# A change to a kernel

A Trainium2 kernel in raw Bass. Each change is traced through the code before it is run; then its result is given, and at the end why.

## The inputs

The reference program's inputs, by name, type and shape:

~~~text
L0_attn_x: float32 [8, 512, 256]
L0_attn_norm_w: float32 [256]
L0_attn_norm_b: float32 [256]
L0_attn_in_w: float32 [256, 1024]
L0_attn_in_b: float32 [1024]
L0_attn_conv_w: float32 [512, 4]
L0_attn_conv_b: float32 [512]
L0_attn_bc_w: float32 [512, 32]
L0_attn_bc_b: float32 [32]
L0_attn_dtr_w: float32 [512, 16]
L0_attn_dtr_b: float32 [16]
L0_attn_dt_w: float32 [16, 512]
L0_attn_dt_b: float32 [512]
L0_attn_out_w: float32 [512, 256]
L0_attn_out_b: float32 [256]
L0_ffn_wqkv: float32 [2, 256, 1536]
L0_ffn_q_scale: float32 [2, 64]
L0_ffn_k_scale: float32 [2, 64]
L0_ffn_wo: float32 [2, 512, 256]
L0_ffn_ln_g: float32 [2, 256]
L0_ffn_ln_b: float32 [2, 256]
L0_ffn_w1: float32 [2, 256, 1364]
L0_ffn_b1: float32 [2, 1364]
L0_ffn_w2: float32 [2, 682, 256]
L0_ffn_b2: float32 [2, 256]
L1_attn_Wq: float32 [256, 1024]
L1_attn_Wk: float32 [256, 1024]
L1_attn_Wv: float32 [256, 1024]
L1_attn_Wf: float32 [256, 1024]
L1_attn_Wb: float32 [256, 16]
L1_attn_A_log: float32 [16]
L1_attn_dt_bias: float32 [1024]
L1_attn_Wg: float32 [256, 1024]
L1_attn_bg: float32 [1024]
L1_attn_Wo: float32 [1024, 256]
L1_attn_norm_w: float32 [64]
L1_ffn_W1: float32 [1024, 256]
L1_ffn_W2: float32 [256, 1024]
L1_ffn_ln_g: float32 [256]
L1_ffn_ln_b: float32 [256]
L1_ffn_router_W: float32 [128, 256]
L1_ffn_router_b: float32 [128]
L1_ffn_raw_U: float32 [128, 256]
L1_ffn_raw_V: float32 [128, 256]
L1_ffn_gamma: float32 [1, 1, 256]
~~~

## The kernel

This version passes the check below. Parts that the changes do not touch are left out, as marked.

~~~python
from contextlib import ExitStack
import numpy as np
import concourse.bass as bass
from concourse import mybir
F32 = mybir.dt.float32
BF16 = mybir.dt.bfloat16
ACT = mybir.ActivationFunctionType
ALU = mybir.AluOpType
AX = mybir.AxisListType.X
P = 128
B, L, H = 8, 512, 256
NT = L // P
# ... lines 13 to 15 left out
INNER, NS, CONV, DTR = 512, 16, 4, 16
IC = INNER // P
DEPTH, NH, DH, WIN = 2, 8, 64, 128
FI = NH * DH
FC = FI // P
HID = int(H * 4 * 2 / 3)
UC = -(-HID // P)
LAST = HID - (UC - 1) * P
QK_SCALE = 8.0
LH, LD = 16, 64
KD = LH * LD
KC = KD // P
NB, FF, TOPK, TAU, UNIT_EPS = 128, 1024, 8, 10.0, 1e-6
FFC = FF // P
def shape_constants():
    half = np.arange(0, DH, 2, dtype=np.float32)
# ... lines 32 to 46 left out
    after = (i[None, :] > i[:, None]).astype(np.float32)
# ... lines 48 to 59 left out
class Banks:
    def __init__(self, products, banks, filled, emptied):
        self.banks, self.filled_sem, self.emptied_sem = banks, filled, emptied
        self.place, self.by, self.nth, count = {}, [], [], {}
        for i, (key, engine) in enumerate(products):
# ... lines 65 to 71 left out
    def claim(self, pe, key):
        before = self.place[key] - len(self.banks)
        if before >= 0:
            pe.wait_ge(self.emptied_sem[self.by[before]], self.nth[before])
        return self.bank(key)
    def filled(self, eng, key):
        eng.wait_ge(self.filled_sem, self.place[key] + 1)
        return self.bank(key)
    def emptied(self, eng, key):
        i = self.place[key]
        eng.wait_ge(self.emptied_sem[self.by[i]], self.nth[i])
class Chain:
    def __init__(self, eng, sem):
        self.eng, self.sem, self.count = eng, sem, 0
# ... lines 86 to 89 left out
def split3(ap, n):
    return ap.rearrange("p (a b) -> p a b", a=n)
def spread(column, shape):
    return column.unsqueeze(2).to_broadcast(shape)
def end_of_turn(eng, arrived, go):
    eng.drain().then_inc(arrived, 1)
    eng.wait_ge(go, 1)
    eng.sem_clear(go)
# ... lines 98 to 105 stand in the diff
    return [4 * (p // 2) + 2 * i + p % 2 for i in range(2)]
def block_products():
    out = [(("hT", 0, t), "act") for t in range(NT)]
    out += [(("q", 0, 0), "dve"), (("k", 0, 0), "dve"), (("v", 0, 0), "act")]
    for l in range(DEPTH):
        out += [(("qT", l, 0), "act"), (("kT", l, 0), "act")]
# ... lines 112 to 121 stand in the diff
        for f in range(UC):
            out += [(("gate", l, f), "act"), (("up", l, f), "dve")]
        if l + 1 < DEPTH:
# ... lines 125 to 129 left out
            out += [(("down", l, t), "dve") for t in range(NT)]
    return out
# ... lines 132 to 138 stand in the diff
    return out + [(("ssm", i), "dve") for i in range(NT // 2)]
def stage_one(nc, w, mid, consts):
    with ExitStack() as ctx:
        def sb(name, shape, dt=F32):
            return ctx.enter_context(nc.sbuf_tensor("one_" + name, shape, dt))
        turn_sems = []
        def sem(name, per_turn=True):
            s = ctx.enter_context(nc.semaphore("one_" + name))
            if per_turn:
                turn_sems.append(s)
            return s
        ps = ctx.enter_context(nc.psum_tensor("one_ps", [P, 8, 512], F32))
        ident = sb("ident", [P, P])[:]
# ... lines 152 to 159 stand in the diff
        wqkv = sb("wqkv", [P, DEPTH, HC, 3 * FI])
        wo = sb("wo", [P, DEPTH, FC, H])
        w1 = sb("w1", [P, DEPTH, HC, 2 * HID])
        w2 = sb("w2", [P, DEPTH, UC, H])
        col = sb("col", [P, 64])
        cols, at = {}, 0
        for name, n in (("norm_w", HC), ("norm_b", HC), ("in_b", 2 * IC), ("conv_b", IC), ("dt_b", IC),
                        ("ln_g", DEPTH * HC), ("ln_b", DEPTH * HC), ("b1", DEPTH * 2 * UC)):
# ... lines 168 to 175 stand in the diff
        one = sb("one", [P, 1])
        zeros = sb("zeros", [1, P])
        zero_row = zeros[0:1, :]
        xf = sb("xf", [P, NT, H])
        xs = sb("xs", [P, NT, H])
# ... lines 181 to 197 stand in the diff
        var = sb("var", [P, NT])
        rstd = sb("rstd", [P, NT])
# ... lines 200 to 207 stand in the diff
        dt = sb("dt", [P, IC, L])
        bcr = sb("bcr", [NS, 3, L])
        rounded = bcr[:, 2, :].bitcast(BF16).rearrange("p (i t) -> p i t", i=2)
        left = scratch[0:NS]
        bc3 = sb("bc3", [64 + NS, 2, L], BF16)
        pick3 = sb("pick3", [64 + NS, NS], BF16)
# ... lines 214 to 222 left out
        FB = Banks(block_products(), [ps[:, i, :] for i in range(5)], sem("blk_filled"),
                   {"act": sem("blk_act_emptied"), "dve": sem("blk_dve_emptied")})
        MB = Banks(ssm_products(), [ps[:, 5 + i, :] for i in range(3)], sem("ssm_filled"),
# ... lines 226 to 228 left out
        shifted = [[sem(f"shifted_{l}_{t}") for t in range(NT)] for l in range(DEPTH)]
# ... lines 230 to 236 left out
        sq_ready = sem("sq_ready")
        ssq_ready = sem("ssq_ready")
# ... lines 239 to 244 stand in the diff
        xa_ready = sem("xa_ready")
        pre_ready = sem("pre_ready")
# ... lines 247 to 257 left out
            a, n = CONST_AT[name]
            return consts[:, a:a + n]
# ... lines 260 to 274 stand in the diff
        for l in range(DEPTH):
            weight_loads += [
# ... lines 277 to 279 left out
                (w2[:, l, 0:UC - 1], w["L0_ffn_w2"][l, 0:(UC - 1) * P].rearrange("(c p) n -> p c n", p=P)),
                (w2[0:LAST, l, UC - 1], w["L0_ffn_w2"][l, (UC - 1) * P:HID]),
                (w2[LAST:LAST + 1, l, UC - 1], w["L0_ffn_b2"][l:l + 1]),
# ... lines 283 to 285 left out
            for part in range(2):
                at, b1 = (2 * l + part) * UC, w["L0_ffn_b1"][l, part * HID:(part + 1) * HID]
# ... lines 288 to 322 left out
        def _(pe):
            def mm(out, lhsT, rhs, first, last):
                return pe.matmul(out, lhsT, rhs, start=first, stop=last)
            def close(product, banks):
                product.then_inc(banks.filled_sem, 1)
            def turn(banks, key, source, n):
                bank = banks.claim(pe, key)
                for i in range(n):
                    last = pe.transpose(bank[:, i * P:(i + 1) * P], source(i), ident)
                close(last, banks)
            def ssm_inputs():
                pe.wait_ge(zn_ready, NT)
                for c in range(HC):
                    turn(MB, ("zT", c), lambda t: xs[:, t, c * P:(c + 1) * P], NT)
                MB.emptied(pe, ("zT", HC - 1))
                ssm_project("xb", 0)
            def ssm_project(name, first_chunk):
                for f in range(IC):
                    bank = MB.claim(pe, (name, f))
                    at = (first_chunk + f) * P
                    for c in range(HC):
                        last = mm(bank, in_w[:, c, at:at + P], zT[:, c, :], c == 0, c == HC - 1)
# ... lines 345 to 357 stand in the diff
            def ssm_mean():
                bank = MB.claim(pe, ("mean",))
                pe.wait_ge(dt_ready, IC)
                for c in range(IC):
                    last = mm(bank[0:NS, :], mean_w[:], dt[:, c, :], c == 0, c == IC - 1)
                close(last, MB)
            def ssm_row(place):
                if place not in ROW_AT:
                    return
                n = ROW_AT[place]
                if n == 0:
                    pe.wait_ge(bc_split, 1)
                pick = pick3[:, n:n + 1].to_broadcast([64 + NS, P])
                for i, name in enumerate(("Brow", "Crow")):
                    bank = MB.claim(pe, (name, n))
                    close(mm(bank, pick, bc3[:, i, :], True, True), MB)
# ... lines 374 to 379 left out
            def project(l, t, names):
                FB.emptied(pe, ("hT", l, t))
                for name in names:
                    i = "qkv".index(name)
                    bank = FB.claim(pe, (name, l, t))
                    for c in range(HC):
                        last = mm(bank, hT[:, c * L + t * P:c * L + (t + 1) * P], wqkv[:, l, c, i * FI:(i + 1) * FI],
                                  c == 0, c == HC - 1)
                    close(last, FB)
# ... lines 389 to 393 left out
            def scores(l, t):
# ... lines 395 to 398 left out
                for p in range(0, PAIRS, 2):
                    banks = [split3(FB.claim(pe, ("s", l, t, p + i)), 2) for i in range(2)]
                    for h in range(2):
                        for k in range(0 if t else 1, 2):
                            for i in range(2):
                                head = score_heads(p + i)[h]
                                rows = slice(i * DH, (i + 1) * DH)
                                last = mm(banks[i][:, h, k * P:(k + 1) * P], qT[rows, head // 2, :],
                                          kT[rows, (g + k - 1) % 2, head // 2, :], True, True)
                                if h == 1 and k == 1:
                                    close(last, FB)
            def turn_p(l, t):
                g = l * NT + t
                for p in range(PAIRS):
                    bank = FB.claim(pe, ("pT", l, t, p)).rearrange("p (h k q) -> p h k q", h=2, k=2)
                    pe.wait_ge(p_ready, g * PAIRS + p + 1)
                    for h in range(2):
                        for k in range(0 if t else 1, 2):
                            last = pe.transpose(bank[:, h, k, :], sm[:, p, h, k * P:(k + 1) * P], ident)
# ... lines 418 to 433 stand in the diff
                for c in range(FC):
                    last = mm(bank[:, 0:H], oT[:, c, :], wo[:, l, c, :], c == 0, c == FC - 1)
                close(last, FB)
            def ffn_in(l, t):
                pe.wait_ge(n_ready, l * NT + t + 1)
                turn(FB, ("nT", l, t), lambda c: xs[:, t, c * P:(c + 1) * P], HC)
            def ffn_hidden(l, f):
                if f == 0:
                    FB.emptied(pe, ("nT", l, NT - 1))
                m = P if f < UC - 1 else LAST
                for name, at in (("gate", HID), ("up", 0)):
                    bank = FB.claim(pe, (name, l, f))
# ... lines 446 to 456 left out
            def ssm_out():
                pe.wait_ge(gated_ready, IC)
                for i in range(NT // 2):
                    bank = MB.claim(pe, ("ssm", i))
                    for t in (2 * i, 2 * i + 1):
                        out = bank[:, (t % 2) * H:(t % 2 + 1) * H]
                        for c in range(IC):
                            mm(out, y[:, c, t * P:(t + 1) * P], out_w[:, c, :], c == 0, False)
                        last = mm(out, ones[:], out_b[:], False, True)
                    close(last, MB)
            pe.wait_ge(wload, 16 * len(weight_loads))
            pe.wait_ge(setup, 1)
            with pe.Fori(0, B):
                for t in range(NT):
                    features(0, t)
                project(0, 0, "qkv")
                ssm_inputs()
                for l in range(DEPTH):
                    turn_qk(l, 0)
                    for t in range(NT):
# ... lines 477 to 483 stand in the diff
                        if (l, t) == (0, 0):
# ... lines 485 to 493 stand in the diff
                            turn_qk(l, t + 1)
                        attend_out(l, t)
                        if (l, t) == (0, 0):
# ... lines 497 to 508 stand in the diff
                        ffn_down(l, 0)
                        ffn_down(l, 1)
                        features(n, 0)
                        ffn_down(l, 2)
                        project(n, 0, "qk")
                        ffn_down(l, 3)
# ... lines 515 to 521 stand in the diff
                end_of_turn(pe, arrived, go["pe"])
        @block.scalar
        def _(act):
            def run(out, src, func, **kw):
                return nc.scalar.activation(out, src, func, **kw)
            def free(instruction, banks):
                instruction.then_inc(banks.emptied_sem["act"], 1)
            def ssm_inputs():
                for c in range(HC):
                    free(run(zT[:, c, :], MB.filled(act, ("zT", c)), ACT.Identity,
                             scale=cols["norm_w"][:, c:c + 1], bias=cols["norm_b"][:, c:c + 1]), MB)
                for f in range(IC):
                    free(run(xb[:, f, CONV - 1:], MB.filled(act, ("xb", f)), ACT.Identity,
                             bias=cols["in_b"][:, f:f + 1]), MB)
            def ssm_silus():
                for f in range(IC):
                    act.wait_ge(conv_ready, (CONV - 1) * IC + f + 1)
                    run(xa[:, f, :], y[:, f, :], ACT.Silu).then_inc(xa_ready, 1)
                for f in range(IC):
# ... lines 541 to 549 stand in the diff
                    run(dt[:, c, :], dt[:, c, :], ACT.Exp).then_inc(e_ready, 1)
                for c in range(IC):
                    act.wait_ge(e_ready, c + 1)
                    run(dt[:, c, :], dt[:, c, :], ACT.Ln, bias=one[:]).then_inc(sp_ready, 1)
            def take_row(place):
                if place not in ROW_AT:
                    return
                n = ROW_AT[place]
                src = MB.filled(act, ("Brow", n))
                if n >= 2:
                    act.wait_ge(bx_ready, IC * (n - 1))
                free(run(brow[:, n % 2, :], src, ACT.Copy), MB)
            def decays(place, half=None):
                if place not in ROW_AT:
                    return
                n = ROW_AT[place]
                for c in range(IC) if half is None else range(2 * half, 2 * half + 2):
                    i = n * IC + c
                    if i == 0:
                        act.wait_ge(dt_ready, IC)
                    if i >= 4:
                        act.wait_ge(scanned, i - 3)
                    run(decay[:, i % 4, :], dt[:, c, :], ACT.Exp, scale=-(n + 1.0)).then_inc(decay_ready, 1)
            def features(l, t):
                src = FB.filled(act, ("hT", l, t))[:, 0:HC * P]
                free(run(hT_write[:, :, t * P:(t + 1) * P], split3(src, HC), ACT.Copy), FB)
            def square(l, t, i):
                g = l * NT + t
                bank = FB.filled(act, ("qk"[i], l, t))
                if 2 * g + i >= 1:
                    act.wait_ge(ssq_ready, 2 * g + i)
                if t == 0 and l and i == 0:
# ... lines 582 to 588 stand in the diff
            def attention(l, t):
                g = l * NT + t
# ... lines 591 to 601 stand in the diff
                    first, last = score_heads(p)
                    free(run(pT[:, first:last + 1:2, k:2, :], src[:, :, k:2, :], ACT.Copy), FB)
                decays((l, t, 0))
                for p in range(PAIRS):
                    exps(p)
                    if p == 1:
# ... lines 608 to 613 stand in the diff
                    square(l, t + 1, 1)
                take(2)
                take(3)
                if (l, t) == (0, 0):
# ... lines 618 to 627 stand in the diff
                    turned_qk(l, t + 1)
            def ffn_features(l, t):
                src = FB.filled(act, ("nT", l, t))
                for c in range(HC):
                    at = l * HC + c
                    last = run(hT_write[:, c, t * P:(t + 1) * P], src[:, c * P:(c + 1) * P], ACT.Identity,
                               scale=cols["ln_g"][:, at:at + 1], bias=cols["ln_b"][:, at:at + 1])
                free(last, FB)
            def ffn_gates(l):
# ... lines 637 to 642 stand in the diff
                    free(run(gl[0:m, f % 2, :], src[0:m, :], ACT.Gelu, bias=cols["b1"][0:m, at:at + 1]), FB)
            act.wait_ge(wload, 16 * len(weight_loads))
            act.wait_ge(setup, 1)
            with act.Fori(0, B):
# ... lines 647 to 650 left out
                values(0, 0)
# ... lines 652 to 654 left out
                for l in range(DEPTH):
                    for t in range(NT):
# ... lines 657 to 665 stand in the diff
                        n = l + 1
                        features(n, 0)
                        square(n, 0, 0)
                        square(n, 0, 1)
# ... lines 670 to 677 stand in the diff
        def _(dve):
            chain = Chain(dve, dve_chain)
            norms = [0]
            def tt(out, a, b, op):
                return nc.vector.tensor_tensor(out, a, b, op)
            def norm(src, dst, signal, tiles=range(NT)):
                cut = slice(tiles[0], tiles[-1] + 1)
                for t in tiles:
                    last = nc.vector.bn_stats(stat[:, t, :], src[:, t, :])
                chain(last)
                for t in tiles:
                    last = nc.vector.bn_aggr(mv[:, t, :], stat[:, t, :])
                chain(last)
# ... lines 691 to 693 left out
                for t in tiles:
                    nc.vector.tensor_scalar(dst[:, t, :], src[:, t, :], mv[:, t, 0:1], rstd[:, t:t + 1],
                                            ALU.subtract, ALU.mult).then_inc(signal, 1)
            def convolve():
                for k in range(CONV):
                    for f in range(IC):
# ... lines 700 to 703 left out
                        else:
                            dve.wait_ge(conv_ready, (k - 1) * IC + f + 1)
                            ins = nc.vector.scalar_tensor_tensor(
                                out=y[:, f, :], in0=xb[:, f, k:k + L], scalar=conv_w[:, f, k:k + 1],
                                in1=y[:, f, :], op0=ALU.mult, op1=ALU.add)
                        ins.then_inc(conv_ready, 1)
            def rate_inputs():
                for c in range(IC):
                    nc.vector.tensor_scalar(dt[:, c, :], MB.filled(dve, ("dt", c)), cols["dt_b"][:, c:c + 1],
                                            20.0, ALU.add, ALU.min).then_inc(MB.emptied_sem["dve"], 1)
            def clip_rates():
                for c in range(IC):
                    dve.wait_ge(sp_ready, c + 1)
# ... lines 717 to 723 stand in the diff
                rows = bcr[:, 0:2, :]
                chain(nc.vector.tensor_copy(bc3[0:NS], rows))
                chain(tt(left, rows, bc3[0:NS], ALU.subtract))
                chain(nc.vector.tensor_copy(rounded, left))
                nc.vector.tensor_copy(bc3[32:32 + NS], rounded)
                tt(bc3[64:64 + NS], left, rounded, ALU.subtract).then_inc(bc_split, 1)
            def scans(place, halves=(0, 1)):
                if place not in ROW_AT:
                    return
                for half in halves:
                    first = ROW_AT[place] * IC + 2 * half
                    pair = (first, first + 1)
                    for i in pair:
                        dve.wait_ge(decay_ready, i + 1)
                        dve.wait_ge(bx_ready, i + 1)
                        s = st[:, i % 4, :]
                        nc.vector.tensor_tensor_scan(s, decay[:, i % 4, :], s, 0.0, ALU.mult, ALU.add)\
                            .then_inc(scanned, 1)
                    for i in pair:
                        n, c = STEPS[i]
                        crow = MB.filled(dve, ("Crow", n))
                        dve.wait_ge(scanned, i + 1)
                        dst = y[:, c, :] if n == 0 else st[:, i % 4, :]
                        ins = tt(dst, st[:, i % 4, :], crow, ALU.mult)
                        ins.then_inc(MB.emptied_sem["dve"] if c == IC - 1 else hc_ready, 1)
            def rotate(l, t):
                g = l * NT + t
                for i, name in enumerate("qk"):
# ... lines 752 to 758 left out
                    rows = qk[:, i, :].rearrange("p (h d) -> p h d", h=NH)
                    dve.wait_ge(sq_ready, 2 * g + i + 1)
                    tt(rows, heads, cos, ALU.mult)
                    tt(turned.rearrange("p (h s d) -> p h s d", h=NH, s=2), swapped, sin, ALU.mult)\
                        .then_inc(FB.emptied_sem["dve"], 1)
# ... lines 764 to 767 left out
            def normalize(l, t):
                g = l * NT + t
                for i in range(2):
                    rows = qk[:, i, :].rearrange("p (h d) -> p h d", h=NH)
                    dve.wait_ge(rnorm_ready, 2 * g + i + 1)
                    tt(rows, rows, spread(rnorm[:, i, :], [P, NH, DH]), ALU.mult).then_inc(qk_ready, 1)
            def attention(l, t):
                g = l * NT + t
                lo = 0 if t else P
                for p in range(PAIRS):
                    bank = split3(FB.filled(dve, ("s", l, t, p)), 2)
                    if g:
                        FB.filled(dve, ("pT",) + ATT[g - 1] + (p,))
                    s = sm[:, p, :, lo:2 * P]
                    tt(s, bank[:, :, lo:2 * P], window[:, lo:2 * P].unsqueeze(1)
# ... lines 783 to 788 stand in the diff
                if t + 1 < NT:
                    normalize(l, t + 1)
# ... lines 791 to 803 stand in the diff
                add_rows(("wo", l, t), t)
                scans((l, t, 1), (1,))
# ... lines 806 to 808 left out
            def add_rows(key, t):
                tt(xf[:, t, :], xf[:, t, :], FB.filled(dve, key)[:, 0:H], ALU.add)\
                    .then_inc(FB.emptied_sem["dve"], 1)
# ... lines 812 to 815 left out
            def hidden(l, f):
                m = P if f < UC - 1 else LAST
                at = 2 * l * UC + f
                bank = FB.filled(dve, ("up", l, f))
                FB.emptied(dve, ("gate", l, f))
                nc.vector.scalar_tensor_tensor(
                    out=u[0:m, f, :], in0=bank[0:m, :], scalar=cols["b1"][0:m, at:at + 1],
                    in1=gl[0:m, f % 2, :], op0=ALU.add, op1=ALU.mult).then_inc(FB.emptied_sem["dve"], 1)
            def add_ssm():
                for i in range(NT // 2):
                    pair = slice(2 * i, 2 * i + 2)
                    tt(xf[:, pair, :], xf[:, pair, :], split3(MB.filled(dve, ("ssm", i)), 2), ALU.add)\
                        .then_inc(MB.emptied_sem["dve"], 1)
            dve.memset(xb[:], 0.0)
            dve.memset(hT[:], 0.0)
            dve.memset(hid[32:64, (UC - 1) * L:UC * L], 1.0)
            dve.memset(zeros[:], 0.0)
            prepare = Chain(dve, setup_chain)
            prepare(dve.memset(bc3[:], 0.0))
            prepare(dve.memset(pick3[:], 0.0))
            dve.memset(ones[:], 1.0)
            dve.memset(one[:], 1.0)
# ... lines 838 to 840 left out
            for i in range(3):
                nc.vector.tensor_copy(pick3[32 * i:32 * i + NS, :], ident[0:NS, 0:NS])
            table = rope_table.rearrange("p (k t d) -> p k t d", k=4, t=NT)
            for l in range(DEPTH):
                for i in range(2):
                    s = scales[:, i, l, :]
                    flip = split3(s, 2)[:, ::-1, :]
# ... lines 848 to 853 left out
            with dve.Fori(0, B):
                chain.count = norms[0] = 0
# ... lines 856 to 862 left out
                for l in range(DEPTH):
                    for t in range(NT):
# ... lines 865 to 882 stand in the diff
                            hidden(l, f)
                            if f == 3:
                                dve.wait_ge(x_again, 16)
                                MB.emptied(dve, ("ssm", NT // 2 - 1))
                                chain(tt(xf[:], xf[:], xs[:], ALU.add))
# ... lines 888 to 891 left out
        def _(pool):
# ... lines 893 to 929 left out
            def row_inputs(place, half):
                if place in ROW_AT:
                    inputs(2 * ROW_AT[place] + half)
            def row_sums(place, half):
                if place in ROW_AT:
                    sums(2 * ROW_AT[place] + half)
            pool.wait_ge(setup, 1)
            with pool.Fori(0, B):
# ... lines 938 to 941 left out
                for l in range(DEPTH):
                    for t in range(NT):
                        row_inputs((l, t, 0), 0)
                        row_inputs((l, t, 0), 1)
                        if t + 1 < NT:
                            inverse_norms(l * NT + t + 1)
                        row_sums((l, t, 0), 0)
                        row_inputs((l, t, 1), 0)
                        row_sums((l, t, 0), 1)
                        if t == NT - 1:
                            inverse_roots(0, NT - 1)
                        row_inputs((l, t, 1), 1)
                        row_sums((l, t, 1), 0)
# ... lines 955 to 969 stand in the diff
                    nc.gpsimd.tensor_tensor(y[:, f, :], y[:, f, :], xb[:, f, CONV - 1:], ALU.mult)\
                        .then_inc(gated_ready, 1)
# ... lines 972 to 996 left out
def stage_two(nc, w, mid, result, consts):
    with ExitStack() as ctx:
        def sb(name, shape, dt=F32):
            return ctx.enter_context(nc.sbuf_tensor("two_" + name, shape, dt))
        turn_sems = []
        def sem(name, per_turn=True):
            s = ctx.enter_context(nc.semaphore("two_" + name))
            if per_turn:
                turn_sems.append(s)
            return s
# ... lines 1007 to 1043 left out
        rows = big[0:1].rearrange("p c t -> p (c t)")[:, 0:2 * KD + NB]
# ... lines 1045 to 1061 left out
        sm = sb("sm", [P, LH, P])
# ... lines 1063 to 1066 left out
        oT = sb("oT", [P, KC, P])
# ... lines 1068 to 1077 left out
        BK = Banks(mixer_products(), [ps[:, i, :] for i in range(8)], sem("filled"),
                   {"act": sem("act_emptied"), "dve": sem("dve_emptied")})
# ... lines 1080 to 1121 left out
        for half in range(2):
            part = slice(half * LD, (half + 1) * LD)
# ... lines 1124 to 1147 left out
        def _(pe):
            def mm(out, lhsT, rhs, first, last):
                return pe.matmul(out, lhsT, rhs, start=first, stop=last)
            def close(product):
                product.then_inc(BK.filled_sem, 1)
            def turn(key, source, n):
                bank = BK.claim(pe, key)
                for i in range(n):
                    last = pe.transpose(bank[:, i * P:(i + 1) * P], source(i), ident)
                close(last)
# ... lines 1158 to 1222 left out
            with pe.Fori(0, B):
# ... lines 1224 to 1238 left out
                for t in range(NT):
# ... lines 1240 to 1244 left out
                    for j in range(LH // QUAD):
                        bank = BK.claim(pe, ("s", t, j))
                        for i, h in enumerate(score_quad(j)):
                            part = slice(h % 2 * LD, (h % 2 + 1) * LD)
# ... lines 1249 to 1264 left out
                    for i in range(2):
                        bank = BK.claim(pe, ("o", t, i))
                        part = slice(i * LD, (i + 1) * LD)
# ... lines 1268 to 1284 left out
        def _(act):
            def run(out, src, func, **kw):
                return nc.scalar.activation(out, src, func, **kw)
            def take(dst, key, func, **kw):
# ... lines 1289 to 1291 left out
                run(dst, src, func, **kw).then_inc(BK.emptied_sem["act"], 1)
# ... lines 1293 to 1305 left out
            run(squares, ubasis[:], ACT.Square, accum_out=unit[:, 0:1]).then_inc(prep["act"], 1)
            act.wait_ge(prep["act"], 1)
            run(squares, vbasis[:], ACT.Square, accum_out=unit[:, 1:2]).then_inc(prep["act"], 1)
            run(rate[:], rate[:], ACT.Exp).then_inc(prep["act"], 1)
# ... lines 1310 to 1315 left out
            run(decay_all[:], rate[:, LH:], ACT.Exp, scale=float(P)).then_inc(prep["act"], 1)
            act.wait_ge(prep["dve"], 4)
            act.wait_ge(prep["pool"], 2)
            with act.Fori(0, B):
# ... lines 1320 to 1327 left out
                run(alpha, r[:], ACT.Exp).then_inc(er_ready, 1)
                act.wait_ge(er_ready, 1)
                run(alpha, alpha, ACT.Ln, bias=one[:]).then_inc(alpha_ready, 1)
                act.wait_ge(mass_ready, 1)
                run(mass[:, 1, :], mass[:, 0, :], ACT.Tanh).then_inc(tanh_ready, 1)
# ... lines 1333 to 1356 left out
        def _(dve):
            chain = Chain(dve, dve_chain)
            norms = [0]
            def tt(out, a, b, op):
                return nc.vector.tensor_tensor(out, a, b, op)
            def by_head(ap):
                return ap.rearrange("p (h d) -> p h d", d=LD)
            def norm(src, dst, signal):
# ... lines 1365 to 1373 left out
                for t in range(NT):
                    nc.vector.tensor_scalar(dst[:, t, :], src[:, t, :], mv[:, t, 0:1], rstd[:, t:t + 1],
                                            ALU.subtract, ALU.mult).then_inc(signal, 1)
            def route():
                nc.vector.tensor_scalar(r[:], split3(BK.filled(dve, ("r",)), NT), -TAU, TAU, ALU.max, ALU.min)\
                    .then_inc(BK.emptied_sem["dve"], 1)
# ... lines 1380 to 1394 left out
                tt(rest, split3(BK.filled(dve, ("hl",)), NT), alpha, ALU.mult)\
                    .then_inc(BK.emptied_sem["dve"], 1)
# ... lines 1397 to 1399 left out
                tt(rest, rest, spread(mass[:, 3, :], [P, NT, NB]), ALU.mult).then_inc(hz_ready, 1)
            def add_result(t):
                tt(xi[:, t, :], xi[:, t, :], BK.filled(dve, ("y", t))[:, 0:H], ALU.add)\
                    .then_inc(BK.emptied_sem["dve"], 1)
# ... lines 1404 to 1406 left out
            def output_norm(t):
                dve.wait_ge(gated, t + 1)
                dve.wait_ge(on_ready, t + 1)
                tt(by_head(o[:]), by_head(o[:]), spread(on[:], [P, LH, LD]), ALU.mult).then_inc(o_ready, 1)
# ... lines 1411 to 1417 left out
            nc.vector.tensor_scalar(rate[:], rate[:], -1.0, -1e30, ALU.mult, ALU.max).then_inc(prep["dve"], 1)
# ... lines 1419 to 1432 left out
            nc.vector.tensor_scalar(ubasis[:], ubasis[:], unit[:, 0:1], None, ALU.mult).then_inc(prep["dve"], 1)
# ... lines 1434 to 1438 left out
            with dve.Fori(0, B):
# ... lines 1440 to 1445 left out
                nc.vector.tensor_scalar(qnorm[:].rearrange("p t h -> p (t h)"), BK.filled(dve, ("nq",))[:, 0:NT * LH],
                                        1e-24, None, ALU.max).then_inc(BK.emptied_sem["dve"], 1)
                for t in range(NT):
# ... lines 1449 to 1454 left out
                    for j in range(LH // QUAD):
# ... lines 1456 to 1459 left out
                        tt(sm[:, first:last + 1:2, :], bank, decay_s[:, first:last + 1:2, :], ALU.mult)\
                            .then_inc(BK.emptied_sem["dve"], 1)
# ... lines 1462 to 1466 left out
                    tt(rows_v, rows_v, spread(kn[:], [P, LH, LD]), ALU.mult).then_inc(v_ready, 1)
# ... lines 1468 to 1471 left out
                    for i in range(2):
                        out = by_head(o[:])[:, i:LH:2, :]
                        tt(out, by_head(BK.filled(dve, ("o", t, i))), by_head(g[:])[:, i:LH:2, :], ALU.mult)\
                            .then_inc(BK.emptied_sem["dve"], 1)
                    if t + 1 < NT:
                        if t:
                            chain(tt(state[:], state[:], spread(decay_all[:], [P, LH // 2, LD]), ALU.mult))
                        for i in range(2):
                            bank = split3(BK.filled(dve, ("u", t, i)), 4)
                            for half in range(2):
                                part = slice(half * LD, (half + 1) * LD)
# ... lines 1483 to 1487 left out
                            ins.then_inc(BK.emptied_sem["dve"], 1)
# ... lines 1489 to 1493 left out
        def _(pool):
            steps = Chain(pool, pool_chain)
            norms = [0]
            def tt(out, a, b, op):
                return nc.gpsimd.tensor_tensor(out, a, b, op)
# ... lines 1499 to 1504 left out
            def output_squares(t):
                BK.emptied(pool, ("o", t, 1))
                tt(sqs[:], o[:], o[:], ALU.mult).then_inc(osq_ready, 1)
            def output_gates(t):
                pool.wait_ge(osq_ready, t + 1)
                BK.emptied(pool, ("g", t, 1))
                tt(o[:], o[:], gate[:], ALU.mult).then_inc(gated, 1)
# ... lines 1512 to 1520 left out
            with pool.Fori(0, B):
# ... lines 1522 to 1524 left out
                for f in range(KC):
                    BK.emptied(pool, ("q", f))
                    tt(big[:, f, :], qT[:, f, :], qT[:, f, :], ALU.mult).then_inc(qsq_ready, 1)
# ... lines 1528 to 1531 left out
                for t in range(NT):
# ... lines 1533 to 1536 left out
                    tt(sqs[:], k[:, t % 2, :], k[:, t % 2, :], ALU.mult).then_inc(ksq_ready, 1)
                    if t:
                        BK.filled(pool, ("o", t - 1, 1))
                        tt(qd[:], qT[:, :, t * P:(t + 1) * P], decay_q[:], ALU.mult).then_inc(qd_ready, 1)
# ... lines 1541 to 1543 left out
                    tt(kn[:], kn[:], beta[:, t, :], ALU.mult).then_inc(kn_ready, 1)
# ... lines 1545 to 1578 left out
~~~

## The check

Each version is built for the chip and then run in the instruction-level simulator with its race detector on. The run must end, and the outputs must be finite and agree with the reference within bounds. A version can fail by a data race, a semaphore race, a deadlock, NaN or inf, wrong values, a read of memory that it has not written, or a refusal by the build. The simulator fills memory that was never written with NaN and refuses most reads of bytes that still belong to an earlier tile.

## Change 1, to the kernel above

~~~diff
--- before.py
+++ after.py
@@ -98,8 +98,9 @@
 ATT = [(l, t) for l in range(DEPTH) for t in range(NT)]
 PAIRS = FC
 STEPS = [(n, c) for n in range(NS) for c in range(IC)]
-PLACES = [(0, t, i) for t in range(1, NT) for i in range(2)] + ["ffn", "layer"] \
-    + [(1, t, i) for t in range(NT) for i in range(2)]
+FFN_ROWS = 3
+PLACES = [(0, t, i) for t in range(1, NT) for i in range(2)] + [("ffn", i) for i in range(FFN_ROWS)] \
+    + [(1, t, i) for t in range(NT) for i in range(2)][:-1]
 ROW_AT = {place: n for n, place in enumerate(PLACES)}
 assert len(PLACES) == NS
 def score_heads(p):
@@ -112,10 +113,8 @@
         for t in range(NT):
             ahead = t + 1 < NT
             out += [(("s", l, t, p), "dve") for p in range(PAIRS)]
-            out += [(("q", l, t + 1), "dve"), (("k", l, t + 1), "dve")] if ahead else []
-            out += [(("pT", l, t, p), "act") for p in range(PAIRS)] + [(("o", l, t), "dve")]
-            out += [(("v", l, t + 1), "act")] if ahead else []
-            out += [(("oT", l, t), "act")]
+            out += [(("q", l, t + 1), "dve"), (("k", l, t + 1), "dve"), (("v", l, t + 1), "act")] if ahead else []
+            out += [(("pT", l, t, p), "act") for p in range(PAIRS)] + [(("oT", l, t), "act")]
             out += [(("qT", l, t + 1), "act"), (("kT", l, t + 1), "act")] if ahead else []
             out += [(("wo", l, t), "dve")]
         out += [(("nT", l, t), "act") for t in range(NT)]
@@ -132,7 +131,7 @@
 def ssm_products():
     out = [(("zT", c), "act") for c in range(HC)]
     out += [(("xb", f), "act") for f in range(IC)] + [(("z", f), "act") for f in range(IC)]
-    out += [(("B",), "act"), (("C",), "act"), (("R",), "act")]
+    out += [(("BCR",), "act")]
     out += [(("dt", c), "dve") for c in range(IC)] + [(("mean",), "dve")]
     for n in range(NS):
         out += [(("Brow", n), "act"), (("Crow", n), "dve")]
@@ -152,8 +151,7 @@
         window = sb("window", [P, 2 * P])
         in_w = sb("in_w", [P, HC, 2 * INNER])
         out_w = sb("out_w", [P, IC, H])
-        bc_w = sb("bc_w", [P, IC, 2 * NS])
-        dtr_w = sb("dtr_w", [P, IC, DTR])
+        bcr_w = sb("bcr_w", [P, IC, 64 + DTR])
         dt_w = sb("dt_w", [DTR, INNER])
         out_b = sb("out_b", [1, H])
         ones = sb("ones", [1, P])
@@ -168,8 +166,7 @@
             cols[name] = col[:, at:at + n]
             at += n
         conv_w = sb("conv_w", [P, IC, CONV])
-        small_b = sb("small_b", [NS, 3])
-        scales = sb("scales", [P, 2, DEPTH, DH])
+        small_b = sb("small_b", [64 + DTR, 1])
         rope = sb("rope", [P, DEPTH, 4, NT, DH])
         mean_w = sb("mean_w", [P, NS])
         neghalf = sb("neghalf", [P, 8])
@@ -181,17 +178,17 @@
         hT = sb("hT", [P, HC * (L + 1)])
         hT_write = hT[:, :].rearrange("p (c t) -> p c t", c=HC)[:, :, 0:L]
         qk = sb("qk", [P, 2, FI])
-        vv = sb("vv", [P, 2, FI])
+        vv = sb("vv", [P, 3, FI])
         qT = sb("qT", [P, PAIRS, P])
         kT = sb("kT", [P, 2, PAIRS, P])
         sm = sb("sm", [P, PAIRS, 2, 2 * P])
+        scales = sm[:, 0, 0, 0:2 * DEPTH * DH].rearrange("p (i l d) -> p i l d", i=2, l=DEPTH)
         hid = sb("hid", [P, UC * L])
         pT = hid[:, 0:NH * 2 * P].rearrange("p (h k q) -> p h k q", h=NH, k=2)
         u = hid[:, :].rearrange("p (f t) -> p f t", f=UC)
         rope_table = hid[:, 0:4 * NT * DH]
         scratch = sb("scratch", [P, 2, L])
         sq, turned, gl = scratch[:, 0, :], scratch[:, 1, :], scratch
-        orow = sb("orow", [P, FI])
         oT = sb("oT", [P, FC, P])
         stat = sb("stat", [P, NT, 6])
         mv = sb("mv", [P, NT, 2])
@@ -200,8 +197,7 @@
         ssq = sb("ssq", [P, 2, NH])
         rnorm = sb("rnorm", [P, 2, NH])
         nmax = sb("nmax", [P, PAIRS, 2])
-        rsum = sb("rsum", [P, 2, NH])
-        rinv = sb("rinv", [P, NH])
+        rsum = sb("rsum", [P, PAIRS, 2])
         xb = sb("xb", [P, IC, L + CONV - 1])
         y = sb("y", [P, IC, L])
         xa = sb("xa", [P, IC, L])
@@ -239,6 +235,7 @@
         rnorm_ready = sem("rnorm_ready")
         qk_ready = sem("qk_ready")
         smax_ready = sem("smax_ready")
+        e_sums_ready = sem("e_sums_ready")
         p_ready = sem("p_ready")
         n_ready = sem("n_ready")
         conv_ready = sem("conv_ready")
@@ -260,15 +257,16 @@
         weight_loads = [
             (ident, const("ident")), (window[:], const("window")), (rope_table, const("rope")), (in_w[:], w["L0_attn_in_w"].rearrange("(c p) n -> p c n", p=P)),
             (out_w[:], w["L0_attn_out_w"].rearrange("(c p) n -> p c n", p=P)),
-            (bc_w[:], w["L0_attn_bc_w"].rearrange("(c p) n -> p c n", p=P)),
-            (dtr_w[:], w["L0_attn_dtr_w"].rearrange("(c p) n -> p c n", p=P)),
+            (bcr_w[:, :, 0:NS], w["L0_attn_bc_w"][:, 0:NS].rearrange("(c p) n -> p c n", p=P)),
+            (bcr_w[:, :, 32:32 + NS], w["L0_attn_bc_w"][:, NS:2 * NS].rearrange("(c p) n -> p c n", p=P)),
+            (bcr_w[:, :, 64:64 + DTR], w["L0_attn_dtr_w"].rearrange("(c p) n -> p c n", p=P)),
             (dt_w[:], w["L0_attn_dt_w"]), (out_b[:], w["L0_attn_out_b"].unsqueeze(0)),
             (conv_w[:], w["L0_attn_conv_w"].rearrange("(c p) k -> p c k", p=P)),
-            (small_b[:, 0:1], w["L0_attn_bc_b"][0:NS].unsqueeze(1)),
-            (small_b[:, 1:2], w["L0_attn_bc_b"][NS:2 * NS].unsqueeze(1)),
-            (small_b[:, 2:3], w["L0_attn_dtr_b"].unsqueeze(1)),
-            (scales[:, 0, :, :], w["L0_ffn_q_scale"].partition_broadcast(P)),
-            (scales[:, 1, :, :], w["L0_ffn_k_scale"].partition_broadcast(P)),
+            (small_b[0:NS, :], w["L0_attn_bc_b"][0:NS].unsqueeze(1)),
+            (small_b[32:32 + NS, :], w["L0_attn_bc_b"][NS:2 * NS].unsqueeze(1)),
+            (small_b[64:64 + DTR, :], w["L0_attn_dtr_b"].unsqueeze(1)),
+            (scales[:, 0], w["L0_ffn_q_scale"].partition_broadcast(P)),
+            (scales[:, 1], w["L0_ffn_k_scale"].partition_broadcast(P)),
         ]
         for name in ("norm_w", "norm_b", "in_b", "conv_b", "dt_b"):
             weight_loads.append((cols[name], w["L0_attn_" + name].rearrange("(c p) -> p c", p=P)))
@@ -345,13 +343,12 @@
                     close(last, MB)
             def ssm_rows():
                 pe.wait_ge(xa_ready, IC)
-                for key, wt in ((("B",), bc_w[:, :, 0:NS]), (("C",), bc_w[:, :, NS:2 * NS]), (("R",), dtr_w[:])):
-                    bank = MB.claim(pe, key)
-                    for c in range(IC):
-                        last = mm(bank[0:NS, :], wt[:, c, :], xa[:, c, :], c == 0, c == IC - 1)
-                    close(last, MB)
+                bank = MB.claim(pe, ("BCR",))
+                for c in range(IC):
+                    last = mm(bank[0:64 + DTR, :], bcr_w[:, c, :], xa[:, c, :], c == 0, c == IC - 1)
+                close(last, MB)
             def ssm_rates():
-                MB.emptied(pe, ("R",))
+                MB.emptied(pe, ("BCR",))
                 for c in range(IC):
                     bank = MB.claim(pe, ("dt", c))
                     close(mm(bank, dt_w[:, c * P:(c + 1) * P], bcr[:, 2, :], True, True), MB)
@@ -418,16 +415,16 @@
                     close(last, FB)
             def attend(l, t):
                 g = l * NT + t
-                bank = FB.claim(pe, ("o", l, t))
+                bank = FB.claim(pe, ("oT", l, t))
+                FB.emptied(pe, ("v", l, t))
                 FB.emptied(pe, ("pT", l, t, PAIRS - 1))
                 for h in range(NH):
+                    rows = slice(h % 2 * DH, (h % 2 + 1) * DH)
                     for k in range(0 if t else 1, 2):
-                        last = mm(bank[:, h * DH:(h + 1) * DH], pT[:, h, k, :],
-                                  vv[:, (g + k - 1) % 2, h * DH:(h + 1) * DH], k == 0 or t == 0, k == 1)
+                        last = mm(bank[rows, h // 2 * P:(h // 2 + 1) * P],
+                                  vv[:, (g + k - 1) % 3, h * DH:(h + 1) * DH], pT[:, h, k, :],
+                                  k == 0 or t == 0, k == 1)
                 close(last, FB)
-            def turn_o(l, t):
-                FB.emptied(pe, ("o", l, t))
-                turn(FB, ("oT", l, t), lambda c: orow[:, c * P:(c + 1) * P], FC)
             def attend_out(l, t):
                 bank = FB.claim(pe, ("wo", l, t))
                 FB.emptied(pe, ("oT", l, t))
@@ -477,7 +474,7 @@
                         scores(l, t)
                         ssm_row((l, t, 0))
                         if t + 1 < NT:
-                            project(l, t + 1, "qk")
+                            project(l, t + 1, "qkv")
                         if (l, t) == (0, 0):
                             ssm_project("z", IC)
                         turn_p(l, t)
@@ -485,9 +482,6 @@
                             ssm_rows()
                         ssm_row((l, t, 1))
                         attend(l, t)
-                        if t + 1 < NT:
-                            project(l, t + 1, "v")
-                        turn_o(l, t)
                         if (l, t) == (0, 0):
                             ssm_rates()
                         if t + 1 < NT:
@@ -497,12 +491,12 @@
                             ssm_mean()
                     for t in range(NT - 1):
                         ffn_in(l, t)
-                    if l == 0:
-                        ssm_row("ffn")
-                    else:
+                    if l:
                         ssm_out()
                     ffn_in(l, NT - 1)
                     for f in range(UC):
+                        if l == 0 and f % 2 == 0:
+                            ssm_row(("ffn", f // 2))
                         ffn_hidden(l, f)
                     if l + 1 < DEPTH:
                         n = l + 1
@@ -515,7 +509,6 @@
                         project(n, 0, "v")
                         for t in range(1, NT):
                             features(n, t)
-                        ssm_row("layer")
                     else:
                         for t in range(NT):
                             ffn_down(l, t)
@@ -541,9 +534,11 @@
                     free(run(xb[:, f, CONV - 1:], MB.filled(act, ("z", f)), ACT.Silu,
                              bias=cols["in_b"][:, IC + f:IC + f + 1]), MB)
             def ssm_rows():
-                for i, name in enumerate("BCR"):
-                    free(run(bcr[:, i, :], MB.filled(act, (name,))[0:NS, :], ACT.Identity,
-                             bias=small_b[:, i:i + 1]), MB)
+                bank = MB.filled(act, ("BCR",))
+                for i in range(3):
+                    last = run(bcr[:, i, :], bank[32 * i:32 * i + NS, :], ACT.Identity,
+                               bias=small_b[32 * i:32 * i + NS, :])
+                free(last, MB)
             def ssm_rates():
                 for c in range(IC):
                     MB.emptied(act, ("dt", c))
@@ -582,7 +577,7 @@
                     FB.emptied(act, ("up", l - 1, UC - 1))
                 run(sq, bank, ACT.Square).then_inc(sq_ready, 1)
             def values(l, t):
-                free(run(vv[:, (l * NT + t) % 2, :], FB.filled(act, ("v", l, t)), ACT.Copy), FB)
+                free(run(vv[:, (l * NT + t) % 3, :], FB.filled(act, ("v", l, t)), ACT.Copy), FB)
             def turned_qk(l, t):
                 for key, dst in ((("qT", l, t), qT[:]), (("kT", l, t), kT[:, (l * NT + t) % 2])):
                     free(run(dst, split3(FB.filled(act, key), PAIRS), ACT.Copy), FB)
@@ -591,11 +586,10 @@
                 lo = 0 if t else P
                 def exps(p):
                     act.wait_ge(smax_ready, g * PAIRS + p + 1)
-                    for h, head in enumerate(score_heads(p)):
+                    for h in range(2):
                         s = sm[:, p, h, lo:2 * P]
-                        last = run(s, s, ACT.Exp, bias=nmax[:, p, h:h + 1],
-                                   accum_out=rsum[:, g % 2, head:head + 1])
-                    last.then_inc(p_ready, 1)
+                        last = run(s, s, ACT.Exp, bias=nmax[:, p, h:h + 1], accum_out=rsum[:, p, h:h + 1])
+                    last.then_inc(e_sums_ready, 1)
                 def take(p):
                     src = FB.filled(act, ("pT", l, t, p)).rearrange("p (h k q) -> p h k q", h=2, k=2)
                     k = 0 if t else 1
@@ -608,6 +602,7 @@
                         take_row((l, t, 0))
                 if t + 1 < NT:
                     square(l, t + 1, 0)
+                    values(l, t + 1)
                 take(0)
                 take(1)
                 if t + 1 < NT:
@@ -618,10 +613,8 @@
                     ssm_rows()
                 take_row((l, t, 1))
                 decays((l, t, 1), 0)
-                if t + 1 < NT:
-                    values(l, t + 1)
+                free(run(oT[:], split3(FB.filled(act, ("oT", l, t)), FC), ACT.Copy), FB)
                 decays((l, t, 1), 1)
-                free(run(oT[:], split3(FB.filled(act, ("oT", l, t)), FC), ACT.Copy), FB)
                 if (l, t) == (0, 0):
                     ssm_rates()
                 if t + 1 < NT:
@@ -637,6 +630,9 @@
                 for f in range(UC):
                     m = P if f < UC - 1 else LAST
                     at = (2 * l + 1) * UC + f
+                    if l == 0 and f % 2 == 0:
+                        take_row(("ffn", f // 2))
+                        decays(("ffn", f // 2))
                     src = FB.filled(act, ("gate", l, f))
                     if f >= 2:
                         FB.emptied(act, ("up", l, f - 2))
@@ -657,9 +653,6 @@
                         attention(l, t)
                     for t in range(NT - 1):
                         ffn_features(l, t)
-                    if l == 0:
-                        take_row("ffn")
-                        decays("ffn")
                     ffn_features(l, NT - 1)
                     ffn_gates(l)
                     if l + 1 < DEPTH:
@@ -670,8 +663,6 @@
                         values(n, 0)
                         for t in range(1, NT):
                             features(n, t)
-                        take_row("layer")
-                        decays("layer")
                         turned_qk(n, 0)
                 end_of_turn(act, arrived, go["act"])
         @block.vector
@@ -717,7 +708,7 @@
                     nc.vector.tensor_scalar(dt[:, c, :], dt[:, c, :], 0.001, 0.1, ALU.max, ALU.min)\
                         .then_inc(dt_ready, 1)
             def split_rows():
-                MB.emptied(dve, ("B",))
+                MB.emptied(dve, ("BCR",))
                 tt(bcr[:, 0, :], bcr[:, 0, :], MB.filled(dve, ("mean",))[0:NS, :], ALU.mult)\
                     .then_inc(MB.emptied_sem["dve"], 1)
                 MB.emptied(dve, ("mean",))
@@ -783,6 +774,11 @@
                        .to_broadcast([P, 2, 2 * P - lo]), ALU.add).then_inc(FB.emptied_sem["dve"], 1)
                     FB.emptied(dve, ("s", l, t, p))
                     nc.vector.tensor_reduce(nmax[:, p, :], s, AX, ALU.max, negate=True).then_inc(smax_ready, 1)
+                for p in range(PAIRS):
+                    dve.wait_ge(e_sums_ready, g * PAIRS + p + 1)
+                    chain(nc.vector.reciprocal(rsum[:, p, :], rsum[:, p, :]))
+                    s = sm[:, p, :, lo:2 * P]
+                    tt(s, s, spread(rsum[:, p, :], [P, 2, 2 * P - lo]), ALU.mult).then_inc(p_ready, 1)
                 if t + 1 < NT:
                     rotate(l, t + 1)
                 scans((l, t, 0), (0,))
@@ -791,13 +787,6 @@
                 scans((l, t, 0), (1,))
                 if t == NT - 1:
                     ffn_norm(l, range(NT - 1))
-                dve.wait_ge(p_ready, (g + 1) * PAIRS)
-                chain(nc.vector.reciprocal(rinv[:], rsum[:, g % 2, :]))
-                bank = FB.filled(dve, ("o", l, t))
-                if g:
-                    FB.filled(dve, ("oT",) + ATT[g - 1])
-                tt(orow[:].rearrange("p (h d) -> p h d", h=NH), bank.rearrange("p (h d) -> p h d", h=NH),
-                   spread(rinv[:], [P, NH, DH]), ALU.mult).then_inc(FB.emptied_sem["dve"], 1)
                 scans((l, t, 1), (0,))
                 if (l, t) == (0, 0):
                     rate_inputs()
@@ -865,18 +854,18 @@
                         attention(l, t)
                     ffn_norm(l, range(NT - 1, NT))
                     if l == 0:
-                        scans("ffn", (0,))
-                        hidden(l, 0)
-                        scans("ffn", (1,))
-                        for f in range(1, UC):
+                        for f in range(UC):
+                            if f % 2 == 0:
+                                scans(("ffn", f // 2), (0,))
                             hidden(l, f)
+                            if f % 2 == 0:
+                                scans(("ffn", f // 2), (1,))
                         add_rows(("down", l, 0), 0)
                         add_rows(("down", l, 1), 1)
                         add_rows(("down", l, 2), 2)
                         rotate(1, 0)
                         add_rows(("down", l, 3), 3)
                         normalize(1, 0)
-                        scans("layer")
                     else:
                         add_ssm()
                         for f in range(UC):
@@ -955,15 +944,12 @@
                         row_sums((l, t, 1), 1)
                     if l == 0:
                         inverse_roots(NT - 1, NT)
-                        row_inputs("ffn", 0)
-                        row_inputs("ffn", 1)
-                        row_sums("ffn", 0)
-                        row_sums("ffn", 1)
+                        for i in range(FFN_ROWS):
+                            for half in range(2):
+                                row_inputs(("ffn", i), half)
+                            for half in range(2):
+                                row_sums(("ffn", i), half)
                         inverse_norms(NT)
-                        row_inputs("layer", 0)
-                        row_inputs("layer", 1)
-                        row_sums("layer", 0)
-                        row_sums("layer", 1)
                 pool.wait_ge(y_added, (NS - 1) * IC)
                 for f in range(IC):
                     MB.emptied(pool, ("z", f))
~~~

### Trace

1. The diff in order.
 - `PLACES`/`FFN_ROWS`: "ffn" and "layer" become three ffn rows, and the last attention place is dropped.
 - `block_products`: `o` goes, `v` moves before `pT`, and `oT` follows `pT`.
 - `ssm_products`: B, C and R become one `BCR`.
 - Buffers: new `bcr_w` [128,4,80], `small_b` [80,1], `vv` three slots, `scales` aliased onto `sm`, `orow` and `rinv` gone, `rsum` [P,4,2].
 - Semaphore `e_sums_ready` is new.
 - Loads: three column bands of `bcr_w`, three partition bands of `small_b`, and `scales`.
 - PE: `ssm_rows`, `ssm_rates`, `attend`, project "qkv" and the ffn rows.
 - ACT: `ssm_rows`, `values` %3, `exps`, order of copies, ffn rows.
 - DVE: softmax division on `sm`, ffn scans.
 - Pool: ffn rows.

2. Row count. (0,t,i) for t=1..3 gives 6, ffn gives 3, and (1,t,i) gives 8-1=7, so 16 = NS. HID=682, UC=6, LAST=42. `f % 2 == 0` holds at f=0,2,4, giving ffn indices 0,1,2. Rows are 0..5, 6..8, 9..15. (1,3,1) is not in `ROW_AT`, and the helpers return. This closes.

3. FB order. Per tile: s 0..3, q 4, k 5, v 6, pT 7..10, oT 11, qT 12, kT 13, wo 14. PE issues scores, project "qkv", turn_p, attend, turn_qk, attend_out: the same order. ACT frees v, pT0..3, oT, qT, kT, and DVE frees s, q, k, wo: both match. The `nth` counts therefore hold.

4. Does the new DVE loop on `e_sums_ready` deadlock? With five banks, k waits for s0, v for s1, pT0 for s2, pT1 for s3, pT2 for q, pT3 for k. The s banks are emptied by the adds, which need no exp. ACT does all four `exps`, DVE then divides and raises `p_ready`, PE fills pT0 and pT1, ACT does `take(0)`, `take(1)` and the second square, and `rotate` empties q and k. pT2 and pT3 follow. ACT's `take_row((l,t,0))` inside the exp loop needs Brow n, whose bank was held by Crow n-2, scanned in an earlier tile. `decays` there needs scanned up to 4n, also reached earlier. No cycle.

5. Is softmax data ordered? `last.then_inc(e_sums_ready, 1)` comes after both heads; DVE waits for g*4+p+1, takes the reciprocal through `chain`, multiplies `sm`, and increments `p_ready`. The rewrite of `sm`, `nmax` and `rsum` for g+1 lies behind `FB.filled(dve, ("pT",) + ATT[g - 1] + (p,))`, and ACT's next exp lies behind `smax_ready`. It closes.

6. `attend`. For head h, output is partitions 0:64 or 64:128, columns (h//2)*128. lhsT is V [128,64] and rhs is pT [128,128]. The result is feature c*128+(h%2)*64+d, as `oT` wants. Each head's group (k=0 start, k=1 add) ends before the next start in the same quadrants. As the Trainium skill's PSUM page states, first_mm clears bits over the bank and written quadrants but not data, so finished heads survive.

7. `vv` slots. In tile g, ACT writes (g+1)%3, the slot of g-2, last read by `attend` of g-1. ACT already waited for `oT` of g-1 to copy it. `attend` waits `FB.emptied(pe, ("v", l, t))`. At g=3→4 slot 1 is written, while attend 3 reads 2 and 0. This closes. The `oT` buffer rewrite waits for oT filled, which PE raises after wo of g-1.

8. `scales` on `sm[:, 0, 0, 0:256]`: 2*2*64=256 fits 2P. DVE reads it in preparation; the first attention write starts on DVE after that. The use lines shown are on DVE. No overlap in loading appears, since `sm` has no other setup writer printed.

9. ffn rows. At n=7, `decays` waits scanned 25..28. DVE raises the last two of those after `hidden(l, 0)`, which needs gate 0 and up 0; ACT has done gate 0 before reaching f=2. At n=8, Brow claims the bank of Crow 6, emptied by the second half-scan after `hidden(0)`. PE at f=4 waits on that and is served. Pool runs inputs then sums per row in the same order. This closes on the printed lines.

10. `BCR` consumers. ACT reads bank rows 0:16, 32:48, 64:80 with the matching `small_b` bands, each written by a load. Only the last copy frees the bank. MB order z, BCR, dt, mean matches. The starts 0, 32, 64 are quadrant starts.

11. Who writes `bcr_w`? The loads are `(bcr_w[:, :, 0:NS], ...)`, `(bcr_w[:, :, 32:32 + NS], ...)`, `(bcr_w[:, :, 64:64 + DTR], ...)`: columns 0:16, 32:48, 64:80. Columns 16:32 and 48:64 remain. Does a memset cover them? The printed memsets name `xb`, `hT`, `hid`, `zeros`, `bc3`, `pick3`, `ones`, `one`. The left-out lines 838 to 840 are untouched by the diff and belong to a file in which `bcr_w` did not exist, so they cannot name it. No added line writes it otherwise.

12. Who reads them? `mm(bank[0:64 + DTR, :], bcr_w[:, c, :], xa[:, c, :], ...)` takes all 80 columns as stationary operand for c=0..3. So 32 columns per chunk, on all 128 partitions, are read unwritten, in the first turn at (0,0). Their products go to bank rows 16:32 and 48:64, as the stationary column picks the output partition. ACT never reads these rows, so good rows are not polluted. The read itself still takes memory that was never written, filled with NaN.

13. Space. `vv` +2048 B, `orow` -2048, `bcr_w` 1280 against 768, `scales` -1024: total falls. Nothing to sum.

14. Weighing. Order, slots, counts and bank accumulation close. The one certain fault, on every schedule, is the PE read of `bcr_w` columns 16:32 and 48:64 in `ssm_rows`. It is met in the first turn before any output exists. It should be reported as a read of unwritten memory; the nearest alternative is the same event reported as NaN on the way. A pass remains possible only if the read of those unused columns is tolerated.

Verdict before the run: it reads memory that it has not written, or goes out of bounds (chance of passing: 12 in 100).

### Result

The version read memory that it had not written, or went out of bounds.

~~~text
RuntimeError: Attempt to read data for sbuf tensor one_bcr_w (id: 10) accessed memory that's partially uninitialized
~~~

## Trying a fix

Steps 11 and 12 found this: `one_bcr_w` in the message is `bcr_w`, whose columns 16:32 and 48:64 no load writes, while `ssm_rows` passes all 80 as `lhsT`. Zeroing just those two gaps supplies the missing writes without touching the loaded bands; `small_b` needs none, because its gap rows are never read.

~~~diff
--- before.py
+++ after.py
@@ -819,4 +819,6 @@
             dve.memset(hT[:], 0.0)
             dve.memset(hid[32:64, (UC - 1) * L:UC * L], 1.0)
+            dve.memset(bcr_w[:, :, NS:32], 0.0)
+            dve.memset(bcr_w[:, :, 32 + NS:64], 0.0)
             dve.memset(zeros[:], 0.0)
             prepare = Chain(dve, setup_chain)
~~~

With 16 + 16 + 16 loaded and 16 + 16 zeroed columns, all 80 are written. The memsets share no byte with the loads. PE waits for `setup`, which likely covers them as it does the neighbouring memsets of `ones` and `hid`. No semaphore count or buffer size changes. The remaining risk is a second fault, in the softmax, the `scales` alias or the ffn rows, that the early stop hid; the trace found none. Chance of passing: 85 in 100.

The patched version passed the check.

The run confirms that the unwritten gap columns were the fault, and no second one shows in the simulator; the patched version was not run on a chip. The patch cures the read and gives up no part of the change: two memsets stand before the turn loop. That `setup` covers them rests on left-out lines. Three products, one per loaded band, would also do, but give up the single product per chunk.

## Why change 1 failed

The rule comes from the check: a matmul's read of SBUF bytes never written is refused, whether or not the result is used. Before the change, `bc_w` and `dtr_w` were each as wide as their load, so every column that a product took had been written.

A chip would likely keep right outputs without the patch (not run). `lhsT.T @ rhs`, from the Trainium skill's TensorE page, sends each stationary column to its own output partition, so stale columns reach only bank rows that ACT never copies. With three banks, the next product in the `BCR` bank is `("dt", 2)`, which overwrites all its rows with a start flag. Only the checker objects.

The trace in hindsight. The verdict before the run was right, and steps 11 and 12 decided it. Step 8 leans on left-out preparation lines for the last reads of `scales`, and step 11 argues soundly that the left-out lines 838 to 840 cannot name a tensor new to the change. The patched version keeps the softmax division, the three `vv` slots, the `scales` alias and the ffn rows, so its pass settles in the simulator what steps 4 to 9 had to weigh. The first result also settles step 14's open alternative: the read was refused before any NaN was reported.

To carry over. When separate weights are packed into one padded tile at quadrant starts and a single matmul takes the full width, compare the columns the loads write with the columns the operand reads, gaps included, even if the gap's output rows are never used.
